# A change to a kernel

A Trainium2 kernel in raw Bass. Each change is traced through the code before it is run; then its result is given, and at the end why.

## The inputs

From the reference program:

~~~python
kernel_name = 'mk_conv_seq_d4_conv_nchw256_r4_36d872'
~~~

The reference program's inputs, by name, type and shape:

~~~text
x: float32 [4, 64, 16, 16]
L0_conv_Wq: float32 [32, 64]
L0_conv_bq: float32 [32]
L0_conv_Wk: float32 [32, 64]
L0_conv_bk: float32 [32]
L0_conv_Wv: float32 [64, 64]
L0_conv_bv: float32 [64]
L1_conv_Wf: float32 [8, 64]
L1_conv_bf: float32 [8]
L1_conv_Wg: float32 [8, 64]
L1_conv_bg: float32 [8]
L1_conv_Wh: float32 [64, 64]
L1_conv_bh: float32 [64]
L1_conv_gamma: float32 [1]
L2_conv_Wq: float32 [64, 64]
L2_conv_Wk: float32 [64, 64]
L2_conv_Wv: float32 [64, 64]
L2_conv_gamma: float32 [1]
L3_conv_gn_w: float32 [64]
L3_conv_gn_b: float32 [64]
L3_conv_qkv_w: float32 [192, 64]
L3_conv_qkv_b: float32 [192]
L3_conv_proj_w: float32 [64, 64]
L3_conv_proj_b: float32 [64]
L3_conv_gproj_w: float32 [64, 64]
L3_conv_gproj_b: float32 [64]
~~~

## The kernel

This version passes the check below. Parts that the changes do not touch are left out, as marked.

~~~python
from contextlib import ExitStack
import numpy as np
import concourse.bass as bass
from concourse import mybir
B, C, N = 4, 64, 256
PAIRS = 2
P = 128
HALF = N // 2
HID0 = 32
HID1 = 8
HEADS, HD = 8, 8
GROUP = 2
KINDS3 = 3
Q_LOW = (2, 3)
K_LOW = (1, 3)
QUAD = 32
MAXROW = KINDS3 * HD
HPG = P // QUAD
HALF_QUAD = QUAD // 2
V_GROUP = HPG * QUAD + HALF_QUAD
EPS = 1e-5
VALUES0 = 4
GROUPS = [
# ... lines 24 to 29 left out
COLS = ["b0", "b1", "bv0", "gamma1", "gamma2", "bq3", "bk3", "ones_rows",
        "gn_w", "gn_b", "proj_b", "gproj_b", "minus_ones_rows", "bv3"]
def places():
    at, where, spans = 0, {}, []
    for group in GROUPS:
        first = at
        for name, width in group:
            where[name] = (at, width)
            at += width
        spans.append((first, at))
    return where, spans, at
def conv_attention_chain(nc: bass.Bass, x: bass.AP, pack: bass.AP, out: bass.AP):
    f32, f32r = mybir.dt.float32, mybir.dt.float32r
    ALU, ACT, AX = mybir.AluOpType, mybir.ActivationFunctionType, mybir.AxisListType
# ... lines 44 to 46 left out
    R = range(PAIRS)
    UNITS = 4 * PAIRS
    with ExitStack() as ctx:
        def sb(name, shape, dt=f32):
            return ctx.enter_context(nc.sbuf_tensor(name, shape, dt))
        def pair_sb(name, shape, dt=f32):
            return [sb(f"{name}{p}", shape, dt) for p in R]
        def pair_sem(name):
            return [ctx.enter_context(nc.semaphore(f"{name}{p}")) for p in R]
        W = sb("W", [P, width])
        def w(name):
            a, n = where[name]
            return W[:, a:a + n]
        def col(name):
            a = where["cols"][0] + COLS.index(name)
            return W[:, a:a + 1]
        ident = w("ident")
        ident_r = sb("ident_r", [P, P], f32r)
# ... lines 65 to 67 left out
        X = pair_sb("X", [P, N])
# ... lines 69 to 71 left out
        V = pair_sb("V", [P, 2, P])
        VS = pair_sb("VS", [P, 2, P])
        NM = [[sb(f"NM{p}{b}", [P, 2]) for b in range(2)] for p in R]
        SUM = pair_sb("SUM", [P, 2, 2])
        RS = pair_sb("RS", [P, 2, 2])
        RB = pair_sb("RB", [P, N])
        ATT = pair_sb("ATT", [P, N])
        E = [[sb(f"E{p}{b}", [P, 2, N]) for b in range(2)] for p in R]
        ET = [[sb(f"ET{p}{b}", [P, 2, N]) for b in range(2)] for p in R]
        ST6 = pair_sb("ST6", [P, 6])
        MV = pair_sb("MV", [P, 2])
        GM = pair_sb("GM", [P, 9])
        half_pow = sb("half_pow", [P, 1])
        XN = pair_sb("XN", [P, N])
        QH, QL = pair_sb("QH", [P, N], f32r), pair_sb("QL", [P, N], f32r)
        KH, KL = pair_sb("KH", [P, N], f32r), pair_sb("KL", [P, N], f32r)
        sel = {k: sb(f"sel_{k}", [P, 2, HEADS, QUAD], f32r) for k in ("qh", "ql", "kh", "kl")}
        QKS = [sb(f"QKS{i}", [P, 2, N], f32r) for i in range(4)]
        QSA = [sb(f"QSA{i}", [P, N], f32r) for i in range(2)]
        NM3 = [sb(f"NM3{i}", [P, 2, HPG]) for i in range(2)]
        AUGW = [sb(f"AUGW{i}", [P, 2, P], f32r) for i in range(2)]
        E3 = [sb(f"E3{i}", [P, HPG, 2, N]) for i in range(3)]
        VA = pair_sb("VA", [P, 2 * 2 * 2, V_GROUP])
        OS = [sb(f"OS{i}", [P, 2, N]) for i in range(2)]
        R3 = [sb(f"R3{i}", [P, 4, HPG]) for i in range(2)]
        ON = sb("ON", [P, 2, 2, C])
        OT = sb("OT", [P, N])
        TB = [sb(f"TB{i}", [P, N]) for i in range(2)]
        RB3 = [sb(f"RB3{i}", [P, 2 * N // QUAD]) for i in range(2)]
        OB = [sb(f"OB{i}", [P, N]) for i in range(2)]
        Y = pair_sb("Y", [P, N])
        PS = [ctx.enter_context(nc.psum_tensor(f"PS{p}", [P, 2048], f32)) for p in R]
        bank_a = [PS[p][:, 0:512] for p in R]
        bank_b = [PS[p][:, 512:1024] for p in R]
        bank_c = [PS[p][:, 1024:1536] for p in R]
        bank_d = [PS[p][:, 1536:2048] for p in R]
# ... lines 108 to 110 left out
        t_late = PS[1][:, 1024:2048]
        row_bank = mix_bank[:, N:2 * N]
        k3_banks = [bank_b[0][:, 0:N], stack_bank[:, 0:N]]
        q3_banks = [bank_a[0][:, 0:N], stack_bank[:, N:2 * N]]
        v3_bank = mix_bank[:, 0:N]
        mean_banks = [stack_bank, mix_bank]
        out_banks = [stack_bank, bank_b[1]]
        x_loaded = pair_sem("x_loaded")
        w_loaded = [ctx.enter_context(nc.semaphore(f"w_loaded{g}")) for g in range(len(GROUPS))]
        prep_vector = ctx.enter_context(nc.semaphore("prep_vector"))
        ones_set = ctx.enter_context(nc.semaphore("ones_set"))
        idle_set = ctx.enter_context(nc.semaphore("idle_set"))
        prep_pool = ctx.enter_context(nc.semaphore("prep_pool"))
        q_made, k_made, v_made = pair_sem("q_made"), pair_sem("k_made"), pair_sem("v_made")
        q_out, k_out, v_out = pair_sem("q_out"), pair_sem("k_out"), pair_sem("v_out")
        a2_made = ctx.enter_context(nc.semaphore("a2_made"))
        a2_out = ctx.enter_context(nc.semaphore("a2_out"))
# ... lines 128 to 137 left out
        x_new = pair_sem("x_new")
        stat = pair_sem("stat")
        group_mean, rstd, xn_out, gfeat_made = (pair_sem(n) for n in
                                                ("group_mean", "rstd", "xn_out", "gfeat_made"))
        q_high, q_low, k_high, k_low = (pair_sem(n) for n in ("q_high", "q_low", "k_high", "k_low"))
        stacked, stack_out, scores3, maxima3, max_high, max_parts = (
            ctx.enter_context(nc.semaphore(n)) for n in
            ("stacked", "stack_out", "scores3", "maxima3", "max_high", "max_parts"))
        aug_made, aug_out, scores_t, exps3, mixed3 = (
            ctx.enter_context(nc.semaphore(n)) for n in
            ("aug_made", "aug_out", "scores_t", "exps3", "mixed3"))
        o_out, turned3, recips3, on_out = (
            ctx.enter_context(nc.semaphore(n))
            for n in ("o_out", "turned3", "recips3", "on_out"))
        blocks_turned, block_recips, blocks_divided, rows_back = (
            ctx.enter_context(nc.semaphore(n))
            for n in ("blocks_turned", "block_recips", "blocks_divided", "rows_back"))
        second_norm = ctx.enter_context(nc.semaphore("second_norm"))
        out_bias_made = ctx.enter_context(nc.semaphore("out_bias_made"))
        back_made, ot_out = (ctx.enter_context(nc.semaphore(n)) for n in ("back_made", "ot_out"))
        proj_made = pair_sem("proj_made")
        y_out, stored = pair_sem("y_out"), pair_sem("stored")
        def heads_of(p):
            return VA[p][:, :, 0:HPG * QUAD].rearrange("t y (j r) -> t y j r", r=QUAD)
        def weights_of(p, m, b, g, j):
            shift = HALF_QUAD * g if p == 1 else 0
            a = ((2 * m + b) * 2 + g) * V_GROUP + j * QUAD - shift
            return VA[p][:, :, :].rearrange("t y w -> t (y w)")[:, a:a + QUAD]
        def rows_of_maxima(u):
            return AUGW[u % 2][:, :, :].rearrange("q h (j r) -> q h j r", r=QUAD)
        def t_of(u, two):
            return t_late if two == 1 and u >= 6 else t_banks
        def mix_of(u):
            if u >= 4:
                return (bank_b[0], mix_bank)[u // 2 - 2][:, 0:N]
            return (stack_bank if 1 <= u <= 3 else mix_bank)[:, 0:N]
        def turned_bank(batch):
            return (stack_bank, turn_bank)[batch]
        def score_bank(two):
            return (s_low, s_high)[two]
        block = ctx.enter_context(nc.Block())
        @block.sync
        def _(sp):
            for p in R:
                sp.dma_start(X[p][:, :], x_pairs[p]).then_inc(x_loaded[p], 16)
            for g, (a, z) in enumerate(spans):
                if g not in (0, VALUES0):
                    sp.dma_start(W[:, a:z], pack[:, a:z]).then_inc(w_loaded[g], 16)
            for p in R:
                sp.wait_ge(y_out[p], 1)
                sp.dma_start(out_pairs[p], Y[p][:, :]).then_inc(stored[p], 16)
            for p in R:
                sp.wait_ge(stored[p], 16)
        ZEROED = 2 * PAIRS + len(sel) + 1
        PREPARED = ZEROED + PAIRS + 1 + 2 * KINDS3
        @block.gpsimd
        def _(pool):
            pool.memset(one_rows[:, :], 1.0).then_inc(ones_set, 1)
            for p in R:
                pool.memset(AUGW[p][:, :, :].bitcast(f32), 0.0).then_inc(prep_pool, 1)
                pool.memset(VA[p][:, :, :], 0.0).then_inc(prep_pool, 1)
            for k in sel:
                pool.memset(sel[k][:, :, :, :].bitcast(f32), 0.0).then_inc(prep_pool, 1)
            pool.memset(half_pow[:, :], -0.5).then_inc(prep_pool, 1)
            pool.wait_ge(prep_pool, ZEROED)
            for p in R:
                pool.memset(heads_of(p)[:, :, :, HD:HD + 1], 1.0)\
                    .then_inc(prep_pool, 1)
            pool.wait_ge(w_loaded[1], 16)
            pool.tensor_copy(ident_r[:, :], ident).then_inc(prep_pool, 1)
            fold = ident.rearrange("p (b h d) -> p b h d", b=2, d=HD)
            for side, low in (("q", Q_LOW), ("k", K_LOW)):
                for kind in range(KINDS3):
                    part = side + ("l" if kind in low else "h")
                    pool.tensor_copy(sel[part][:, :, :, kind * HD:(kind + 1) * HD], fold)\
                        .then_inc(prep_pool, 1)
            def group_rstd(p):
                pool.wait_ge(stat[p], (5, 6)[p])
                pool.tensor_tensor(GM[p][:, 3:4], GM[p][:, 2:3], half_pow[:, :], ALU.pow)\
                    .then_inc(rstd[p], 1)
            def parts_of_maxima(u):
                rows, maxima_u = rows_of_maxima(u), NM3[u % 2][:, :, :]
                pool.wait_ge(maxima3, 2 * u + 2)
                if u >= 2:
                    pool.wait_ge(aug_made, u - 1)
                pool.tensor_copy(rows[:, :, :, MAXROW], maxima_u).then_inc(max_high, 1)
                pool.wait_ge(max_high, u + 1)
                pool.tensor_tensor(rows[:, :, :, MAXROW + 1], maxima_u,
                                   rows[:, :, :, MAXROW].bitcast(f32), ALU.subtract)\
                    .then_inc(max_parts, 1)
            def second_factors():
                m = GM[1]
                pool.wait_ge(rstd[1], 1)
                pool.tensor_tensor(m[:, 4:5], m[:, 3:4], col("gn_w"), ALU.mult)\
                    .then_inc(second_norm, 1)
                pool.wait_ge(second_norm, 1)
                pool.tensor_scalar(m[:, 5:6], m[:, 8:9], m[:, 4:5], col("gn_b"), ALU.mult,
                                   ALU.subtract).then_inc(second_norm, 1)
            def second_normalised():
                m = GM[1]
                pool.wait_ge(second_norm, 2)
                pool.tensor_scalar(m[:, 6:7], MV[1][:, 0:1], m[:, 4:5], m[:, 5:6], ALU.mult,
                                   ALU.subtract).then_inc(second_norm, 1)
                pool.tensor_scalar(XN[1][:, :], X[1][:, :], m[:, 4:5], m[:, 5:6], ALU.mult,
                                   ALU.subtract).then_inc(xn_out[1], 1)
            group_rstd(0)
            group_rstd(1)
            second_factors()
            parts_of_maxima(0)
            second_normalised()
            for u in range(1, UNITS):
                parts_of_maxima(u)
        @block.tensor
        def _(pe):
            def keep_clock(n, bank):
                for _ in range(n):
                    pe.matmul(bank[:, 0:N], idle[:, 0:P], idle[:, :], start=True, stop=True)
            def idle_rows():
                for r, bank in ((2, bank_d[0]), (3, bank_d[1])):
                    rows = slice(r * QUAD, (r + 1) * QUAD)
                    pe.matmul(bank[:, 0:N], idle[rows, 0:P].bitcast(f32),
                              idle[rows, :].bitcast(f32), start=True, stop=True)
            def halves(t, rows, half):
                return t[rows, half * HALF:(half + 1) * HALF]
            def values(layer, tokens, p):
                if layer == 0:
                    pe.wait_ge(w_loaded[VALUES0], 16)
                bank = v3_bank if layer == 3 else bank_c[p][:, 0:N]
                if layer == 3 and p == 1:
                    pe.wait_ge(stat[1], 8)
                    pe.wait_ge(aug_out, 2)
                for half in range(2):
                    mm = pe.matmul(bank[:, half * P:(half + 1) * P],
                                   tokens[:, half * HALF:(half + 1) * HALF], w(f"wv{layer}"),
                                   start=True, stop=True)
                mm.then_inc(v_made[p], 1)
            def values1(p):
                if p == 0:
                    pe.wait_ge(ones_set, 1)
                for half in range(2):
                    to = bank_c[p][:, N + half * P:N + (half + 1) * P]
                    pe.matmul(to, one_rows[:, :], w("vb1"), start=True, stop=False)
                    mm = pe.matmul(to, X[p][:, half * HALF:(half + 1) * HALF], w("wv1"),
                                   start=False, stop=True)
                mm.then_inc(v_made[p], 1)
            def spread_reciprocals(layer, p):
                pe.wait_ge(recips[p], layer + 1)
                if layer == 0 and p == 1:
                    pe.wait_ge(rows_out[0], 1)
                elif layer == 2:
                    pe.wait_ge(rows_out[1 - p], 1 + p)
                for half in range(2):
                    at = p * N + half * HALF
                    for b in range(2):
                        mm = pe.matmul(bank_d[1][b * C:(b + 1) * C, at:at + HALF],
                                       RS[p][:, b, half:half + 1].broadcast_to([P, C]),
                                       ident, start=True, stop=True)
                mm.then_inc(rows_made[p], 1)
            def project(layer, p):
                if layer == 0:
# ... lines 298 to 309 left out
            def query_key_product():
                pe.wait_ge(w_loaded[2], 16)
                pe.matmul(bank_d[0][:, 0:P], w("nq2"), w("nk2"), start=True, stop=True)\
                    .then_inc(a2_made, 1)
            def out_bias_product():
                pe.wait_ge(w_loaded[3], 16)
                pe.matmul(bank_d[0][:, P:P + 1], w("wp3"), col("bv3"), start=True,
                          stop=True).then_inc(out_bias_made, 1)
            def score(layer, p):
                pe.wait_ge(q_out[p], layer + 1)
                if layer < 2:
                    pe.wait_ge(k_out[p], layer + 1)
                lhs = Qs[p]
                rhs = X[p] if layer == 2 else K0s[p]
                size = C if layer == 2 else QUAD
                for half in range(2):
                    for b in range(2):
                        rows = slice(b * size, (b + 1) * size)
                        bank = (bank_a, bank_b)[b][p]
                        mm = pe.matmul(bank[:, half * N:(half + 1) * N], halves(lhs, rows, half),
                                       rhs[rows, :], start=True, stop=True)
                        if half == 1:
                            mm.then_inc(scores[p], 1)
                    if layer == 0:
                        idle_rows()
            def turn(layer, b, p):
                bank = (bank_a, bank_b)[b][p]
                pe.wait_ge(exps[p], 2 * layer + b + 1)
                if layer == 0 and p == 0 and b == 0:
                    pe.wait_ge(w_loaded[1], 16)
                for m in range(2):
                    for n in range(2):
                        tp = pe.transpose(bank[:, m * N + n * HALF:m * N + (n + 1) * HALF],
                                          E[p][b][:, n, m * HALF:(m + 1) * HALF], ident)
                tp.then_inc(turned[p], 1)
            def mix(layer, p):
                pe.wait_ge(v_out[p], layer + 1)
                if layer != 1:
                    pe.wait_ge(turned_out[p], layer // 2 + 1)
                    pe.wait_ge(turned_out1[p], layer // 2 + 1)
                lhs, rhs = (VS[p], E[p]) if layer == 1 else (V[p], ET[p])
                for m in range(2):
                    for b in range(2):
                        mm = pe.matmul(bank_c[p][b * C:(b + 1) * C, 0:N],
                                       lhs[:, m, b * C:(b + 1) * C], rhs[b][:, m, :],
                                       start=(m == 0), stop=(m == 1))
                mm.then_inc(mixed[p], 1)
            def group_means(p):
                pe.wait_ge(stat[p], 2)
                if p == 1:
                    pe.wait_ge(v_out[0], 4)
                pe.matmul(mean_banks[p][:, 0:2], w("gavg"), MV[p][:, :], start=True, stop=True)\
                    .then_inc(group_mean[p], 1)
            def project3(p):
                if p == 0:
                    pe.wait_ge(w_loaded[3], 16)
                    pe.wait_ge(stat[0], 8)
                else:
                    pe.wait_ge(second_norm, 3)
                pe.matmul(mean_banks[p][:, 0:1], w("wg3"), GM[p][:, 6:7], start=True, stop=True)\
                    .then_inc(gfeat_made[p], 1)
                if p == 1:
                    return
                pe.wait_ge(xn_out[p], 1)
                pe.matmul(k3_banks[p], w("wk3"), XN[p][:, :], start=True, stop=True)\
                    .then_inc(k_made[p], 1)
                pe.matmul(q3_banks[p], w("wq3"), XN[p][:, :], start=True, stop=True)\
                    .then_inc(q_made[p], 1)
            def stack(u):
                p, b, g = u // 4, u // 2 % 2, u % 2
                if u == 0:
                    pe.wait_ge(prep_pool, PREPARED)
                else:
                    pe.wait_ge(stack_out, u)
                if u > 5:
                    pe.wait_ge(o_out, u - 4)
                if u == 4:
                    pe.wait_ge(q_low[1], 1)
                for i, side, hi, lo, high, low in ((1, "k", KH, KL, k_high, k_low),
                                                   (0, "q", QH, QL, q_high, q_low)):
                    if u % 4 == 0:
                        pe.wait_ge(high[p], 1)
                        pe.wait_ge(low[p], 1)
                    for part, t in (("h", hi), ("l", lo)):
                        lhs = sel[side + part][:, b, g * HPG:(g + 1) * HPG, :]
                        mm = pe.matmul(stack_bank[:, i * N:(i + 1) * N],
                                       lhs.rearrange("c h r -> c (h r)"), t[p][:, :],
                                       start=(part == "h"), stop=(part == "l"))
                mm.then_inc(stacked, 1)
            def score3(u, two):
                pe.wait_ge(stack_out, u + 1)
                if u > 0:
                    pe.wait_ge(maxima3, 2 * u - 1 + two)
                elif two == 1:
                    pe.wait_ge(x_new[1], 3)
                bank = score_bank(two)
                for half in range(2):
                    for j in (2 * two, 2 * two + 1):
                        rows = slice(j * QUAD, j * QUAD + MAXROW)
                        at = (j % 2) * 2 * N + half * N
                        mm = pe.matmul(bank[:, at:at + N],
                                       QKS[u % 4][rows, 0, half * HALF:(half + 1) * HALF],
                                       QKS[u % 4][rows, 1, :], start=True, stop=True)
                mm.then_inc(scores3, 1)
            def max_rows(u):
                pe.wait_ge(max_parts, u + 1)
                if u == 1:
                    pe.wait_ge(stat[1], 8)
                elif u > 1:
                    pe.wait_ge(o_out, 1)
                for half in range(2):
                    mm = pe.matmul(row_bank[:, half * HALF:(half + 1) * HALF],
                                   AUGW[u % 2][:, half, :], ident_r[:, :], start=True, stop=True)
                mm.then_inc(aug_made, 1)
            def score_t(u, two):
                pe.wait_ge(aug_out, u + 1)
                if u == 0 and two == 0:
                    pe.wait_ge(turned_out[1], 2)
                    pe.wait_ge(turned_out1[1], 2)
                elif u == 6 and two == 1:
                    pe.wait_ge(maxima3, 2 * UNITS)
                elif u == 7:
                    pe.wait_ge(exps3, 13 + two)
                else:
                    pe.wait_ge(exps3, 2 * u + two)
                for m in range(2):
                    for j in (2 * two, 2 * two + 1):
                        rows = slice(j * QUAD, (j + 1) * QUAD)
                        at = (j % 2) * 2 * N + m * N
                        mm = pe.matmul(t_of(u, two)[:, at:at + N],
                                       QKS[u % 4][rows, 1, m * HALF:(m + 1) * HALF],
                                       QSA[u % 2][rows, :], start=True, stop=True)
                mm.then_inc(scores_t, 1)
            def mix3(u):
                p, b, g = u // 4, u // 2 % 2, u % 2
                pe.wait_ge(exps3, 2 * u + 2)
                pe.wait_ge(v_out[p], 4)
                if u == 0:
                    pe.wait_ge(aug_out, 2)
                    pe.wait_ge(v_out[1], 4)
                elif u < 4:
                    pe.wait_ge(stack_out, u + 5)
                elif u == 4:
                    pe.wait_ge(maxima3, 2 * UNITS - 1)
                if u == 6:
                    pe.wait_ge(aug_out, UNITS)
                for m in range(2):
                    for j in range(HPG):
                        mm = pe.matmul(mix_of(u)[j * QUAD:(j + 1) * QUAD, :],
                                       weights_of(p, m, b, g, j), E3[u % 3][:, j, m, :],
                                       start=(m == 0 and (p == 0 or g == 0)),
                                       stop=(m == 1 and (p == 0 or g == 1)))
                mm.then_inc(mixed3, 1)
            def turn3(batch):
                pe.wait_ge(o_out, 4)
                if batch == 0:
                    pe.wait_ge(stack_out, UNITS)
                else:
                    pe.wait_ge(maxima3, 2 * UNITS - 1)
                for g in range(2):
                    for half in range(2):
                        at = (2 * g + half) * P
                        tp = pe.transpose(turned_bank(batch)[:, at:at + P],
                                          OS[batch][:, g, half * HALF:(half + 1) * HALF], ident)
                tp.then_inc(turned3, 1)
            def back3():
                pe.wait_ge(on_out, 2)
                for half in range(2):
                    tp = pe.transpose(stack_bank[:, half * HALF:(half + 1) * HALF],
                                      ON[:, half, :, :].rearrange("q b c -> q (b c)"), ident)
                tp.then_inc(back_made, 1)
            def out3():
                pe.wait_ge(ot_out, 1)
                pe.matmul(stack_bank[:, 0:N], w("wp3"), OT[:, :], start=True, stop=True)\
                    .then_inc(proj_made[0], 1)
            def out_rows(batch):
                p, b = divmod(batch, 2)
                pe.wait_ge(rows_back, batch - 1)
                pe.wait_ge(exps3, 2 * UNITS - 1)
                pe.matmul(out_banks[p][b * C:(b + 1) * C, 0:N], w("wp3_rows"), OB[b][:, :],
                          start=True, stop=True).then_inc(proj_made[p], 1)
            def project_second():
                pe.wait_ge(stack_out, 4)
                pe.wait_ge(xn_out[1], 1)
                pe.matmul(k3_banks[1], w("wk3"), XN[1][:, :], start=True, stop=True)\
                    .then_inc(k_made[1], 1)
                pe.matmul(q3_banks[1], w("wq3"), XN[1][:, :], start=True, stop=True)\
                    .then_inc(q_made[1], 1)
            pe.wait_ge(idle_set, 1)
            keep_clock(9, bank_d[0])
            project(0, 0)
            project(0, 1)
            keep_clock(1, bank_d[0])
            score(0, 0)
            score(0, 1)
            values(0, X[0], 0)
            values(0, X[1], 1)
            keep_clock(3, bank_d[0])
            turn(0, 0, 0)
            turn(0, 1, 0)
# ... lines 510 to 533 left out
            mix(2, 0)
            keep_clock(4, bank_b[0])
            turn(2, 0, 1)
            values(2, X[1], 1)
            group_means(0)
            turn(2, 1, 1)
            spread_reciprocals(2, 1)
            keep_clock(6, bank_b[0])
            project3(0)
            mix(2, 1)
            stack(0)
            values(3, XN[0], 0)
            score3(0, 0)
            score3(0, 1)
            stack(1)
            group_means(1)
            keep_clock(4, bank_b[1])
            score3(1, 0)
            stack(2)
            keep_clock(4, bank_b[1])
            score3(1, 1)
            max_rows(0)
            stack(3)
            score_t(0, 0)
            score3(2, 0)
            project3(1)
            project_second()
            score_t(0, 1)
            max_rows(1)
            score3(2, 1)
            values(3, XN[1], 1)
            score_t(1, 0)
            score3(3, 0)
            mix3(0)
            score_t(1, 1)
            score3(3, 1)
            max_rows(2)
            stack(4)
            score_t(2, 0)
            score3(4, 0)
            stack(5)
            score_t(2, 1)
            max_rows(3)
            score3(4, 1)
            mix3(1)
            score_t(3, 0)
            score3(5, 0)
            stack(6)
            max_rows(4)
            score_t(3, 1)
            score3(5, 1)
            mix3(2)
            score_t(4, 0)
            score3(6, 0)
            stack(7)
            max_rows(5)
            score_t(4, 1)
            score3(6, 1)
            mix3(3)
            score_t(5, 0)
            score3(7, 0)
            turn3(0)
            max_rows(6)
            score_t(5, 1)
            score3(7, 1)
            mix3(4)
            score_t(6, 0)
            score_t(6, 1)
            max_rows(7)
            mix3(5)
            score_t(7, 0)
            score_t(7, 1)
            mix3(6)
            turn3(1)
# ... lines 608 to 613 left out
        def _(act):
            def queries(layer, p):
                if layer == 0 and p == 0:
                    act.wait_ge(w_loaded[0], 16)
                act.wait_ge(q_made[p], layer + 1)
                if layer < 2:
                    rows = slice(0, 2 * HID0)
                    act.activation(Qs[p][rows, :], bank_a[p][rows, 0:N], ACT.Identity,
                                   bias=col(f"b{layer}")[rows, :]).then_inc(q_out[p], 1)
                else:
                    act.activation(Qs[p][:, :], bank_a[p][:, 0:N], ACT.Copy).then_inc(q_out[p], 1)
            def product_out():
                act.wait_ge(a2_made, 1)
                act.activation(A2[:, :], bank_d[0][:, 0:P], ACT.Copy).then_inc(a2_out, 1)
            def values_copy(layer, p):
                act.wait_ge(v_made[p], layer + 1)
                act.activation(V[p][:, :, :].rearrange("t h c -> t (h c)"), bank_c[p][:, 0:N],
                               ACT.Copy).then_inc(v_out[p], 1)
            def exponents(layer, b, p):
                bank = (bank_a, bank_b)[b][p]
                act.wait_ge(maxima[p], 2 * layer + b + 1)
                for half in range(2):
                    e = act.activation(E[p][b][:, half, :], bank[:, half * N:(half + 1) * N],
                                       ACT.Exp, bias=NM[p][b][:, half:half + 1],
                                       accum_out=SUM[p][:, b, half:half + 1])
                e.then_inc(exps[p], 1)
            def reciprocals_copy(layer, p):
                act.wait_ge(rows_made[p], layer // 2 + 1)
                act.activation(RB[p][:, :], bank_d[1][:, p * N:(p + 1) * N], ACT.Copy)\
                    .then_inc(rows_out[p], 1)
            def turned_copy(layer, p):
                act.wait_ge(turned[p], 2 * (layer // 2) + 1)
                act.activation(ET[p][0][:, :, :].rearrange("m h n -> m (h n)"), bank_a[p][:, :],
                               ACT.Copy).then_inc(turned_out[p], 1)
            def high_parts(p):
                act.wait_ge(k_made[p], 1)
                act.wait_ge(stat[p], (9, 7)[p])
                if p == 1:
                    act.wait_ge(q_made[1], 4)
                act.activation(KH[p][:, :], k3_banks[p], ACT.Identity, bias=GM[p][:, 2:3])\
                    .then_inc(k_high[p], 1)
                act.wait_ge(q_made[p], 4)
                act.activation(QH[p][:, :], q3_banks[p], ACT.Identity, bias=col("bq3"))\
                    .then_inc(q_high[p], 1)
            def values3(p):
                act.wait_ge(v_made[p], 4)
                if p == 0:
                    act.wait_ge(prep_pool, PREPARED)
                else:
                    act.wait_ge(aug_out, 2)
                act.activation(heads_of(p)[:, :, :, 0:HD],
                               v3_bank.rearrange("t (y j d) -> t y j d", j=HPG, d=HD),
                               ACT.Copy).then_inc(v_out[p], 1)
            def stack_copy(u):
                act.wait_ge(stacked, u + 1)
                if u >= 4:
                    act.wait_ge(scores_t, 2 * u - 6)
                act.activation(QKS[u % 4][:, :, :].rearrange("r i n -> r (i n)"), stack_bank[:, :],
                               ACT.Identity, bias=col("ones_rows")).then_inc(stack_out, 1)
            def exps_t(u, two):
                act.wait_ge(scores_t, 2 * u + two + 1)
                if u >= 3:
                    act.wait_ge(mixed3, u - 2)
                act.activation(
                    E3[u % 3][:, 2 * two:2 * two + 2, :, :].rearrange("k j m q -> k (j m q)"),
                    t_of(u, two)[:, :], ACT.Exp, scale=float(HD) ** -0.5).then_inc(exps3, 1)
            def o_copy(u):
                act.wait_ge(mixed3, u + 1)
                act.activation(OS[u // 2][:, u % 2, :], mix_of(u), ACT.Copy).then_inc(o_out, 1)
            def ot_copy():
                act.wait_ge(back_made, 1)
                act.activation(OT[:, :], stack_bank[:, 0:N], ACT.Copy).then_inc(ot_out, 1)
# ... lines 686 to 707 left out
            exponents(1, 0, 1)
            exponents(1, 1, 1)
            exponents(2, 0, 0)
            exponents(2, 1, 0)
            values_copy(2, 0)
            turned_copy(2, 0)
            queries(2, 1)
            reciprocals_copy(2, 0)
            exponents(2, 0, 1)
            exponents(2, 1, 1)
            turned_copy(2, 1)
            values_copy(2, 1)
            reciprocals_copy(2, 1)
            high_parts(0)
            stack_copy(0)
            values3(0)
            stack_copy(1)
            stack_copy(2)
            stack_copy(3)
            exps_t(0, 0)
            high_parts(1)
            exps_t(0, 1)
            values3(1)
            exps_t(1, 0)
            o_copy(0)
            exps_t(1, 1)
            stack_copy(4)
            exps_t(2, 0)
            stack_copy(5)
            exps_t(2, 1)
            o_copy(1)
            exps_t(3, 0)
            stack_copy(6)
            exps_t(3, 1)
            o_copy(2)
            exps_t(4, 0)
            stack_copy(7)
            exps_t(4, 1)
            o_copy(3)
            exps_t(5, 0)
            exps_t(5, 1)
            exps_t(6, 0)
            exps_t(6, 1)
            exps_t(7, 0)
            exps_t(7, 1)
            ot_copy()
        @block.vector
        def _(dve):
            dve.memset(idle[:, :].bitcast(f32), 0.0).then_inc(idle_set, 1)
            dve.wait_ge(w_loaded[0], 16)
            for i, name in enumerate(("bk3", "proj_b")):
                dve.scalar_tensor_tensor(feature_bias[:, i:i + 1], col("gproj_b"), 0.1, col(name),
                                         ALU.mult, ALU.add).then_inc(prep_vector, 1)
            def keys(layer, p):
                rows = slice(2 * HID0, 4 * HID0)
                dve.wait_ge(q_made[p], layer + 1)
                dve.tensor_scalar(K0s[p][:, :], bank_a[p][rows, 0:N], col(f"b{layer}")[rows, :],
                                  None, ALU.add).then_inc(k_out[p], 1)
            def row_maxima(layer, b, p):
                bank = (bank_a, bank_b)[b][p]
                dve.wait_ge(scores[p], 2 * layer + b + 1)
                dve.tensor_reduce(NM[p][b][:, :], bank.rearrange("r (h c) -> r h c", h=2), AX.X,
                                  ALU.max, negate=True).then_inc(maxima[p], 1)
            def reciprocals(layer, p):
                dve.wait_ge(exps[p], 2 * layer + 2)
                dve.reciprocal(RS[p][:, :, :], SUM[p][:, :, :]).then_inc(recips[p], 1)
            def scale_values(p):
                dve.wait_ge(v_made[p], 2)
                dve.wait_ge(recips[p], 2)
                dve.tensor_tensor(
                    VS[p].rearrange("t h (b c) -> t h b c", b=2),
                    bank_c[p][:, N:2 * N].rearrange("t (h b c) -> t h b c", h=2, b=2),
                    RS[p].rearrange("t b h -> t h b").unsqueeze(3).broadcast_to([P, 2, 2, C]),
                    ALU.mult).then_inc(v_out[p], 1)
            def turned_copy(layer, p):
                dve.wait_ge(turned[p], 2 * (layer // 2) + 2)
                dve.tensor_copy(ET[p][1][:, :, :].rearrange("m h n -> m (h n)"), bank_b[p][:, :])\
                    .then_inc(turned_out1[p], 1)
            def residual(layer, p):
                dve.wait_ge(mixed[p], layer + 1)
                if layer == 1:
                    dve.scalar_tensor_tensor(X[p][:, :], bank_c[p][:, 0:N], col("gamma1"),
                                             X[p][:, :], ALU.mult, ALU.add).then_inc(x_new[p], 1)
                    return
                dve.wait_ge(rows_out[p], layer // 2 + 1)
# ... lines 793 to 799 left out
            def small(p, n, ins):
                ins.then_inc(stat[p], 1)
                dve.wait_ge(stat[p], n)
            def statistics(p):
                dve.wait_ge(x_new[p], 3)
                small(p, 1, dve.bn_stats(ST6[p][:, :], X[p][:, :]))
                small(p, 2, dve.bn_aggr(MV[p][:, :], ST6[p][:, :]))
            def group_variance(p):
                m = GM[p]
                dve.wait_ge(group_mean[p], 1)
                if p == 1:
                    dve.tensor_copy(m[:, 8:9], mean_banks[1][:, 0:1]).then_inc(stat[1], 1)
                dve.tensor_tensor(m[:, 0:1], MV[p][:, 0:1], mean_banks[p][:, 0:1], ALU.subtract)\
                    .then_inc(stat[p], 1)
                small(p, 4 + p, dve.tensor_scalar(m[:, 7:8], mean_banks[p][:, 1:2], EPS, None,
                                                  ALU.add))
                small(p, 5 + p, dve.scalar_tensor_tensor(m[:, 2:3], m[:, 0:1], m[:, 0:1], m[:, 7:8],
                                                     ALU.mult, ALU.add))
            def normalise():
                p, m = 0, GM[0]
                dve.wait_ge(rstd[p], 1)
                small(p, 6, dve.tensor_tensor(m[:, 4:5], m[:, 3:4], col("gn_w"), ALU.mult))
                small(p, 7, dve.scalar_tensor_tensor(m[:, 5:6], mean_banks[p][:, 0:1], m[:, 4:5],
                                                     col("gn_b"), ALU.mult, ALU.subtract))
                dve.scalar_tensor_tensor(m[:, 6:7], MV[p][:, 0:1], m[:, 4:5], m[:, 5:6],
                                         ALU.mult, ALU.subtract).then_inc(stat[p], 1)
                dve.tensor_scalar(XN[p][:, :], X[p][:, :], m[:, 4:5], m[:, 5:6], ALU.mult,
                                  ALU.subtract).then_inc(xn_out[p], 1)
            def out_bias():
                dve.wait_ge(out_bias_made, 1)
                dve.wait_ge(prep_vector, 2)
                dve.tensor_tensor(feature_bias[:, 1:2], bank_d[0][:, P:P + 1],
                                  feature_bias[:, 1:2], ALU.add).then_inc(prep_vector, 1)
            def global_feature(p):
                m = GM[p]
                dve.wait_ge(gfeat_made[p], 1)
                if p == 0:
                    dve.wait_ge(prep_vector, 3)
                for column, i in ((2, 0), (1, 1)):
                    dve.scalar_tensor_tensor(m[:, column:column + 1], mean_banks[p][:, 0:1], 0.1,
                                             feature_bias[:, i:i + 1], ALU.mult, ALU.add)\
                        .then_inc(stat[p], 1)
            def low_queries(p):
                dve.wait_ge(q_high[p], 1)
                dve.scalar_tensor_tensor(QL[p][:, :], q3_banks[p], col("bq3"),
                                         QH[p][:, :].bitcast(f32), ALU.add, ALU.subtract)\
                    .then_inc(q_low[p], 1)
            def low_keys(p):
                dve.wait_ge(k_high[p], 1)
                if p == 1:
                    dve.wait_ge(q_high[1], 1)
                dve.scalar_tensor_tensor(KL[p][:, :], k3_banks[p], GM[p][:, 2:3],
                                         KH[p][:, :].bitcast(f32), ALU.add, ALU.subtract)\
                    .then_inc(k_low[p], 1)
            def maxima_of(u, two):
                dve.wait_ge(scores3, 2 * u + two + 1)
                if u >= 2:
                    dve.wait_ge(max_parts, u - 1)
                to = NM3[u % 2][:, :, 2 * two:2 * two + 2].rearrange("q h j -> q j h")
                dve.tensor_reduce(to, score_bank(two).rearrange("q (j h k) -> q j h k", j=2, h=2),
                                  AX.X, ALU.max, negate=True).then_inc(maxima3, 1)
            def add_max_rows(u):
                dve.wait_ge(aug_made, u + 1)
                if u >= 2:
                    dve.wait_ge(scores_t, 2 * u - 2)
                dve.scalar_tensor_tensor(QSA[u % 2][:, :], row_bank, col("minus_ones_rows"),
                                         QKS[u % 4][:, 0, :].bitcast(f32), ALU.add, ALU.add)\
                    .then_inc(aug_out, 1)
            def divide3(batch):
                dve.wait_ge(turned3, batch + 1)
                src = turned_bank(batch).rearrange("q (x j r) -> q x j r", x=4, r=QUAD)
                dve.reciprocal(R3[batch][:, :, :], src[:, :, :, HD]).then_inc(recips3, 1)
                dve.wait_ge(recips3, batch + 1)
                for g in range(2):
                    to = ON[:, :, batch, g * HPG * HD:(g + 1) * HPG * HD]
                    d = dve.tensor_tensor(
                        to.rearrange("q h (j d) -> q h j d", d=HD),
                        src[:, 2 * g:2 * g + 2, :, 0:HD],
                        R3[batch][:, 2 * g:2 * g + 2, :].unsqueeze(3)
                        .broadcast_to([P, 2, HPG, HD]), ALU.mult)
                d.then_inc(on_out, 1)
            def divide_rows(b):
                dve.wait_ge(mixed3, 6 + 2 * b)
                dve.transpose(TB[b][:, :], mix_of(5 + 2 * b)).then_inc(blocks_turned, 1)
                dve.wait_ge(blocks_turned, b + 1)
                blocks = TB[b].rearrange("q (x r) -> q x r", r=HALF_QUAD)
                dve.reciprocal(RB3[b][:, :], blocks[:, :, HD]).then_inc(block_recips, 1)
                dve.wait_ge(block_recips, b + 1)
                dve.tensor_tensor(blocks[:, :, 0:HD], blocks[:, :, 0:HD],
                                  RB3[b][:, :].unsqueeze(2).broadcast_to([P, 2 * N // QUAD, HD]),
                                  ALU.mult).then_inc(blocks_divided, 1)
                dve.wait_ge(blocks_divided, b + 1)
                dve.transpose(OB[b][:, :], TB[b][:, :]).then_inc(rows_back, 1)
            def result(p):
                dve.wait_ge(proj_made[p], p + 1)
                dve.scalar_tensor_tensor(Y[p][:, :], out_banks[p][:, 0:N],
                                         GM[p][:, 1:2], X[p][:, :], ALU.add, ALU.add)\
                    .then_inc(y_out[p], 1)
            keys(0, 0)
# ... lines 899 to 924 left out
            turned_copy(2, 0)
            out_bias()
            row_maxima(2, 0, 1)
            row_maxima(2, 1, 1)
            residual(2, 0)
            statistics(0)
            reciprocals(2, 1)
            group_variance(0)
            turned_copy(2, 1)
            normalise()
            global_feature(0)
            low_keys(0)
            low_queries(0)
            residual(2, 1)
            statistics(1)
            maxima_of(0, 0)
            group_variance(1)
            maxima_of(0, 1)
            maxima_of(1, 0)
            add_max_rows(0)
            maxima_of(1, 1)
            global_feature(1)
            maxima_of(2, 0)
            add_max_rows(1)
            maxima_of(2, 1)
            low_keys(1)
            low_queries(1)
            maxima_of(3, 0)
            add_max_rows(2)
            maxima_of(3, 1)
            maxima_of(4, 0)
            add_max_rows(3)
            maxima_of(4, 1)
            maxima_of(5, 0)
            add_max_rows(4)
            maxima_of(5, 1)
            maxima_of(6, 0)
# ... lines 962 to 973 left out
def packed(i):
    where, _, width = places()
    pack = np.zeros((P, width), np.float32)
    def put(name, t):
        a, n = where[name]
        pack[:t.shape[0], a:a + t.shape[1]] = t
    def both(name, wt):
        a, _ = where[name]
        for b in range(2):
            pack[b * C:(b + 1) * C, a + b * C:a + b * C + wt.shape[1]] = wt
    def column(name, v):
        pack[:, where["cols"][0] + COLS.index(name)] = v
# ... lines 986 to 1010 left out
    pack[0:1, where["vb1"][0]:where["vb1"][0] + P] = np.tile(i["L1_conv_bh"], 2)
    column("b0", np.concatenate([np.tile(i["L0_conv_bq"], 2), np.tile(i["L0_conv_bk"], 2)]))
# ... lines 1013 to 1016 left out
    column("bv0", np.tile(i["L0_conv_bv"], 2))
    column("gamma1", i["L1_conv_gamma"][0])
    column("gamma2", i["L2_conv_gamma"][0])
    column("bq3", np.tile(qkv_b[0:C], 2))
    column("bk3", np.tile(qkv_b[C:2 * C], 2))
    column("bv3", np.tile(qkv_b[2 * C:], 2))
    for name, v in (("gn_w", i["L3_conv_gn_w"]), ("gn_b", i["L3_conv_gn_b"]),
                    ("proj_b", i["L3_conv_proj_b"]), ("gproj_b", i["L3_conv_gproj_b"])):
        column(name, np.tile(v, 2))
    rows = np.arange(P)
# ... lines 1027 to 1032 left out
def kernel(**inputs):
    import concourse.bacc as bacc
    from concourse.bass_utils import run_bass_kernel_spmd
    inputs = {k: np.asarray(v) for k, v in inputs.items()}
    arrays = {"x": np.ascontiguousarray(inputs["x"]), "pack": packed(inputs)}
    nc = bacc.Bacc("TRN2", target_bir_lowering=False, num_devices=1)
    args = [nc.dram_tensor(n, a.shape, mybir.dt.from_np(a.dtype), kind="ExternalInput").ap()
            for n, a in arrays.items()]
    args.append(nc.dram_tensor("out", (B, C, 16, 16), mybir.dt.float32, kind="ExternalOutput").ap())
    conv_attention_chain(nc, *args)
    return run_bass_kernel_spmd(nc, [arrays], core_ids=[0]).results[0]["out"]
~~~

## The check

Each version is built for the chip and then run in the instruction-level simulator with its race detector on. The run must end, and the outputs must be finite and agree with the reference within bounds. A version can fail by a data race, a semaphore race, a deadlock, NaN or inf, wrong values, a read of memory that it has not written, or a refusal by the build. The simulator fills memory that was never written with NaN and refuses most reads of bytes that still belong to an earlier tile. The race detector takes semaphore waits and drains, with what follows from them, as order. Queue order serves between TensorE's matmuls and transposes, except in the row-tile case below; on another engine it does not order a compute instruction's write after an earlier compute instruction's read, whatever the distance. It also counts as data races, when nothing orders them, two engines on one PSUM bank and 32-partition quadrant, reads included; two matmuls from different row tiles of one tiling mode into one bank and quadrant; and two Pool instructions in which different Q7 cores both read or both write the same 16 partitions, the cores being counted from each operand's start partition. A wait on an engine's compute instruction covers its earlier compute instructions. Most reads of SBUF or PSUM bytes last written under another tensor's name are refused, padding included.

## Change 1, to the kernel above

~~~diff
--- before.py
+++ after.py
@@ -153,6 +153,9 @@
             ctx.enter_context(nc.semaphore(n))
             for n in ("blocks_turned", "block_recips", "blocks_divided", "rows_back"))
         second_norm = ctx.enter_context(nc.semaphore("second_norm"))
+        first_high, first_parts, first_rows, first_out = (
+            ctx.enter_context(nc.semaphore(n)) for n in
+            ("first_high", "first_parts", "first_rows", "first_out"))
         out_bias_made = ctx.enter_context(nc.semaphore("out_bias_made"))
         back_made, ot_out = (ctx.enter_context(nc.semaphore(n)) for n in ("back_made", "ot_out"))
         proj_made = pair_sem("proj_made")
@@ -215,9 +218,20 @@
                 pool.wait_ge(stat[p], (5, 6)[p])
                 pool.tensor_tensor(GM[p][:, 3:4], GM[p][:, 2:3], half_pow[:, :], ALU.pow)\
                     .then_inc(rstd[p], 1)
+            def parts_of_first():
+                rows, maxima_u = rows_of_maxima(0)[:, :, 0:2], NM3[0][:, :, 0:2]
+                pool.wait_ge(maxima3, 1)
+                pool.tensor_copy(rows[:, :, :, MAXROW], maxima_u).then_inc(first_high, 1)
+                pool.wait_ge(first_high, 1)
+                pool.tensor_tensor(rows[:, :, :, MAXROW + 1], maxima_u,
+                                   rows[:, :, :, MAXROW].bitcast(f32), ALU.subtract)\
+                    .then_inc(first_parts, 1)
             def parts_of_maxima(u):
-                rows, maxima_u = rows_of_maxima(u), NM3[u % 2][:, :, :]
+                heads = slice(2, HPG) if u == 0 else slice(0, HPG)
+                rows, maxima_u = rows_of_maxima(u)[:, :, heads], NM3[u % 2][:, :, heads]
                 pool.wait_ge(maxima3, 2 * u + 2)
+                if u == 0:
+                    pool.wait_ge(first_rows, 1)
                 if u >= 2:
                     pool.wait_ge(aug_made, u - 1)
                 pool.tensor_copy(rows[:, :, :, MAXROW], maxima_u).then_inc(max_high, 1)
@@ -241,6 +255,7 @@
                 pool.tensor_scalar(XN[1][:, :], X[1][:, :], m[:, 4:5], m[:, 5:6], ALU.mult,
                                    ALU.subtract).then_inc(xn_out[1], 1)
             group_rstd(0)
+            parts_of_first()
             group_rstd(1)
             second_factors()
             parts_of_maxima(0)
@@ -411,8 +426,17 @@
                                        QKS[u % 4][rows, 0, half * HALF:(half + 1) * HALF],
                                        QKS[u % 4][rows, 1, :], start=True, stop=True)
                 mm.then_inc(scores3, 1)
+            def max_rows_first():
+                pe.wait_ge(first_parts, 1)
+                pe.wait_ge(stat[1], 5)
+                for half in range(2):
+                    mm = pe.matmul(row_bank[:, half * HALF:(half + 1) * HALF],
+                                   AUGW[0][:, half, :], ident_r[:, :], start=True, stop=True)
+                mm.then_inc(first_rows, 1)
             def max_rows(u):
                 pe.wait_ge(max_parts, u + 1)
+                if u == 0:
+                    pe.wait_ge(first_out, 1)
                 if u == 1:
                     pe.wait_ge(stat[1], 8)
                 elif u > 1:
@@ -422,7 +446,10 @@
                                    AUGW[u % 2][:, half, :], ident_r[:, :], start=True, stop=True)
                 mm.then_inc(aug_made, 1)
             def score_t(u, two):
-                pe.wait_ge(aug_out, u + 1)
+                if u == 0 and two == 0:
+                    pe.wait_ge(first_out, 1)
+                else:
+                    pe.wait_ge(aug_out, u + 1)
                 if u == 0 and two == 0:
                     pe.wait_ge(turned_out[1], 2)
                     pe.wait_ge(turned_out1[1], 2)
@@ -549,16 +576,16 @@
             group_means(1)
             keep_clock(4, bank_b[1])
             score3(1, 0)
+            max_rows_first()
             stack(2)
-            keep_clock(4, bank_b[1])
             score3(1, 1)
+            score_t(0, 0)
             max_rows(0)
             stack(3)
-            score_t(0, 0)
             score3(2, 0)
             project3(1)
+            score_t(0, 1)
             project_second()
-            score_t(0, 1)
             max_rows(1)
             score3(2, 1)
             values(3, XN[1], 1)
@@ -723,10 +750,10 @@
             values3(0)
             stack_copy(1)
             stack_copy(2)
+            exps_t(0, 0)
             stack_copy(3)
-            exps_t(0, 0)
+            exps_t(0, 1)
             high_parts(1)
-            exps_t(0, 1)
             values3(1)
             exps_t(1, 0)
             o_copy(0)
@@ -858,12 +885,21 @@
                 to = NM3[u % 2][:, :, 2 * two:2 * two + 2].rearrange("q h j -> q j h")
                 dve.tensor_reduce(to, score_bank(two).rearrange("q (j h k) -> q j h k", j=2, h=2),
                                   AX.X, ALU.max, negate=True).then_inc(maxima3, 1)
+            def add_first_rows():
+                dve.wait_ge(first_rows, 1)
+                rows = slice(0, C)
+                dve.scalar_tensor_tensor(QSA[0][rows, :], row_bank[rows, :],
+                                         col("minus_ones_rows")[rows, :],
+                                         QKS[0][rows, 0, :].bitcast(f32), ALU.add, ALU.add)\
+                    .then_inc(first_out, 1)
             def add_max_rows(u):
+                rows = slice(C, P) if u == 0 else slice(0, P)
                 dve.wait_ge(aug_made, u + 1)
                 if u >= 2:
                     dve.wait_ge(scores_t, 2 * u - 2)
-                dve.scalar_tensor_tensor(QSA[u % 2][:, :], row_bank, col("minus_ones_rows"),
-                                         QKS[u % 4][:, 0, :].bitcast(f32), ALU.add, ALU.add)\
+                dve.scalar_tensor_tensor(QSA[u % 2][rows, :], row_bank[rows, :],
+                                         col("minus_ones_rows")[rows, :],
+                                         QKS[u % 4][rows, 0, :].bitcast(f32), ALU.add, ALU.add)\
                     .then_inc(aug_out, 1)
             def divide3(batch):
                 dve.wait_ge(turned3, batch + 1)
@@ -940,6 +976,7 @@
             maxima_of(0, 0)
             group_variance(1)
             maxima_of(0, 1)
+            add_first_rows()
             maxima_of(1, 0)
             add_max_rows(0)
             maxima_of(1, 1)
~~~

### Trace

1. The hunks in order.
 - Four new semaphores: `first_high`, `first_parts`, `first_rows`, `first_out`.
 - Pool: new `parts_of_first` (AUGW[0], NM3[0], heads 0:2). `parts_of_maxima(0)` is cut to heads 2:4 and gains a wait on `first_rows`.
 - Pool order: `parts_of_first()` goes between the two `group_rstd` calls.
 - PE: new `max_rows_first` (writes `row_bank`). `max_rows(0)` gains a wait on `first_out`.
 - PE: `score_t(0, 0)` waits on `first_out` instead of `aug_out`.
 - PE order: `max_rows_first` follows `score3(1, 0)`, one `keep_clock` goes, `score_t(0, 0)` precedes `max_rows(0)`, and `score_t(0, 1)` precedes `project_second`.
 - ACT order: `exps_t(0, 0)`, `stack_copy(3)`, `exps_t(0, 1)`, `high_parts(1)`.
 - DVE: new `add_first_rows` (partitions 0:64 of QSA[0]). `add_max_rows(0)` is cut to 64:128. `add_first_rows` goes after `maxima_of(0, 1)`.

2. Does `parts_of_first` read and write safely? `pool.wait_ge(maxima3, 1)` covers `maxima_of(0, 0)`, which wrote NM3[0] heads 0:2. `maxima_of(0, 1)` writes heads 2:4, which are disjoint bytes. The zeroing of AUGW[0] precedes the Pool wait for `ZEROED`. The subtract waits for `first_high` 1. NM3[0] is next rewritten by `maxima_of(2, 0)`, which waits `max_parts` 1, a later Pool increment that covers the first-head reads. All operands are SBUF and start at partition 0, so each core keeps its own 16 partitions. This closes.

3. Can Pool rewrite AUGW[0] under the first matmuls? `max_rows_first` reads all 128 stationary columns, including the MAXROW and MAXROW+1 columns of heads 2 and 3, still zero. `parts_of_maxima(0)` waits `first_rows` 1, attached to the second matmul, before writing them. The zeros and `ident_r` are covered by `prep_pool` at `PREPARED` in `stack(0)`. Closed by the `first_rows` wait.

4. Is `row_bank` free when `max_rows_first` writes it? `row_bank = mix_bank[:, N:2 * N]`, and `mean_banks[1]` is `mix_bank`. The values copy of pair 0 out of `v3_bank` finished before `group_means(1)`, through `v_out[0]` 4. `group_variance(1)` reads the mean in three instructions: counts 3 (`tensor_copy`), 4 (`tensor_tensor`) and 5 (`tensor_scalar`), after the two of `statistics(1)`. The sixth reads only GM. So `pe.wait_ge(stat[1], 5)` covers every reader, and this place closes.

5. Does `add_first_rows` order correctly with its neighbours? It waits `first_rows` 1. QKS[0] was copied before `score3(0, 0)` waited `stack_out` 1, earlier on PE, so it is ready. Its inputs are one PSUM tensor, one SBUF tensor and a pointer scalar, starting at partition 0; in `add_max_rows(0)` all start at partition 64. `max_rows(0)` overwrites `row_bank` only after `first_out` 1. `score_t(0, 0)` reads QSA[0] rows 0:64 for j = 0, 1, which are exactly those written. `score_t(0, 1)` reads rows 64:128 after `aug_out` 1. These close.

6. Is there a cycle? PE reaches `max_rows_first` after `score3(1, 0)` (`stack_out` 2, `maxima3` 1). DVE passes `group_variance(1)` from `group_means(1)`, and Pool passes `parts_of_first` on `maxima3` 1. PE then needs `stack_out` 2 for `stack(2)`, and `maxima3` 2 for `score3(1, 1)`, which DVE gives before `add_first_rows`. `score_t(0, 0)` lets ACT do `exps_t(0, 0)` and then `stack_copy(3)`. `stack(3)` and `score3(2, 0)` need `stack_out` 3, from `stack_copy(2)`, ahead of those. `score_t(0, 1)` needs `aug_out` 1 and `exps3` 1. `project_second` needs `stack_out` 4, from `stack_copy(3)`, before `exps_t(0, 1)` in ACT's order. `high_parts(1)` comes after both. No cycle appears.

7. What went with the moved wait of `score_t(0, 0)`? Before the change PE ran `max_rows(0)`, `stack(3)`, `score_t(0, 0)`, `score3(2, 0)`, `project3(1)`. There `pe.wait_ge(aug_out, 1)` stood before `project3(1)`, so the DVE read of `row_bank` was finished. After the change PE runs `score_t(0, 0)` (`first_out` 1), `max_rows(0)`, `stack(3)`, `score3(2, 0)`, `project3(1)`, and only then `score_t(0, 1)` with `aug_out` 1.

8. `project3(1)` writes `mean_banks[1][:, 0:1]`, that is `mix_bank` column 0 on the output partitions of `wg3`. `add_max_rows(0)` reads `row_bank[64:128, :]`, columns 256 to 511 of the same `mix_bank`, in quadrants 2 and 3. The definition of `mix_bank` is in left-out lines. `mix_bank[:, 0:N]` and `[:, N:2 * N]`, with N = 256, make 512 fp32, one 2 KiB bank if it is a bank view like the `bank_*` views. The waits of `max_rows(1)` on `stat[1]` 8 guard the same sharing. The Trainium skill's PSUM page says that a TensorE write and a VectorE read on one bank and quadrant collide even at disjoint columns.

9. Can any other wait before `project3(1)` cover `add_max_rows(0)`? The candidates are:
 - `max_rows(0)`: `max_parts` 1 and `first_out` 1, both before the read.
 - `stack(3)`: `stack_out` 3, from ACT's `stack_copy(2)`, which depends on `stacked` 3 only.
 - `score3(2, 0)`: `stack_out` 3 and `maxima3` 2·2−1+0 = 3. DVE order is `maxima_of(0, 0)` 1, `maxima_of(0, 1)` 2, `add_first_rows`, `maxima_of(1, 0)` 3, `add_max_rows(0)`, `maxima_of(1, 1)` 4. Count 3 falls just before the read.
 - `project3(1)`: `second_norm` 3, from Pool's `second_normalised`. Pool's chain waits `stat[1]` 6, `rstd[1]`, `second_norm` 1, `maxima3` 2, `first_rows` 1, `max_high` 1 and `second_norm` 2; none follows `aug_out`.
 Nothing orders the read before the write. In the other direction, `add_max_rows(0)` waits `aug_made` 1, from `max_rows(0)`, which is earlier than `project3(1)`, so the write is not ordered first either.

10. Remaining places. `max_rows(1)` comes after `score_t(0, 1)` and waits `stat[1]` 8, so its own write of `row_bank` is safe. The dropped `keep_clock(4, bank_b[1])` carried no wait. `project_second` after `score_t(0, 1)` still has its own `stack_out` 4. `exps_t(0, 1)` before `high_parts(1)` only moves reads within ACT. No second fault shows.

11. Weighing. The handoffs for the split rows are well guarded, but moving `score_t(0, 0)` to `first_out` removed the only wait that held `project3(1)` behind the DVE read of `mix_bank`. The missing order exists on every schedule, and a detector that goes by waits should report it whatever the timing. The values would probably still be right in the simulator, since the columns are disjoint. The forecast is a PSUM bank conflict between `project3(1)` and `add_max_rows(0)`; the small doubt is the unseen definition of `mix_bank`.

Verdict before the run: it fails with a data race (chance of passing: 6 in 100).

### Result

The version failed with a data race.

~~~text
PsumBankConflict: PSUM bank conflict (core 0): PE WRITE(PS0) and the earlier DVE READ(PS0) both use PSUM bank 2, partitions 64-95, and nothing orders them: the earlier instruction is DVE instruction #66 and engine PE is only synchronized with DVE instructions through #65.
Prior Instruction I-1072 : DVE TensorScalarPtr wait:S[aug_made]>=1 out=[dt.float32r@QSA0_set+16384:[[256, 64], [1, 256]]] in=[dt.float32@PS0_set+132352:[[2048, 64], [1, 256]], dt.float32@W_set+128140:[[2000, 64], [1, 1]], dt.float32@QKS0_set+32768:[[512, 64], [1, 256]]] op0=AluOpType.add reverse0=False op1=AluOpType.add reverse1=False apply_transpose=False is_tensor_scalar_addr=False is_scalar_tensor_tensor=True is_tensor_tensor_scan=False negate_second_output=False  update:S[aug_out]++1
Current Instruction I-435 :  PE Matmult wait:S[second_norm]>=3 out=[dt.float32@PS0_set+1024:[[2048, 128], [1, 1]]] in=[dt.float32@GM1_set+6:[[9, 128], [1, 1]], dt.float32@W_set+1552:[[2000, 128], [1, 128]]] start_tensor_calc=True stop_tensor_calc=True tile_size=(128, 128) tile_position=(0, 0)  update:S[gfeat_made1]++1
~~~

## Trying a fix

Steps 7 to 9 found it: `project3(1)` is PE I-435, waiting only `second_norm` 3, and `add_max_rows(0)` is DVE I-1072, instruction #66, while PE is synchronized through #65. `project3(1)` must itself wait for `aug_out` 1; that keeps the early `score_t(0, 0)`.

~~~diff
--- before.py
+++ after.py
@@ -382,4 +382,5 @@
                 else:
                     pe.wait_ge(second_norm, 3)
+                    pe.wait_ge(aug_out, 1)
                 pe.matmul(mean_banks[p][:, 0:1], w("wg3"), GM[p][:, 6:7], start=True, stop=True)\
                     .then_inc(gfeat_made[p], 1)
~~~

The wait puts the DVE read of `row_bank` before the write of `mean_banks[1]`. It adds no cycle: `add_max_rows(0)` needs `aug_made` 1 from `max_rows(0)` and `scores3` 3 from `score3(1, 0)`, both earlier on PE. Later uses of the bank keep their `stat[1]` 8 and `aug_out` 2 waits. The remaining risk is a second conflict hidden behind the first, perhaps through `t_banks`, whose definition is left out. Chance of passing: 92 in 100.

The patched version passed the check.

The run confirms that `pe.wait_ge(aug_out, 1)` cures the race and that neither a deadlock nor a second fault lay behind it; the patched version was not run on a chip. It adds only the order that was missing. What it gives up is the overlap of `project3(1)` with `add_max_rows(0)`; `score_t(0, 1)`, next on PE, waits for the same count anyway. The early `score_t(0, 0)` and the split rows stay. The try says that `project3(1)` must itself wait; placed after `score_t(0, 1)`, it would have the same order from the `aug_out` 1 wait there (not run).

## Why change 1 failed

The deciding rule, stated by the check and by the Trainium skill's PSUM page, is that two engines may not share a bank and quadrant unordered, even at disjoint columns. Before the change, the `aug_out` 1 wait of `score_t(0, 0)`, ahead of `project3(1)` on PE, gave that order. The PSUM page reports an error status and wrong data for a colliding read, so a run of the failing version on the chip could go wrong whenever the two overlap (not run).

The trace in hindsight. The forecast was right. Step 9 decided it: it took each wait before `project3(1)` in turn and found `maxima3` 3 one DVE instruction short of the read. Step 8 gave the shared bank and quadrants.

In step 10, "only moves reads within ACT" leaves out writes: `exps_t(0, 1)` also writes half of `E3[0]`, and `high_parts(1)` writes `KH[1]` and `QH[1]`. The conclusion drawn there held.

Step 8 rested on the left-out definition of `mix_bank`. The message settles it, placing both accesses in one bank of PS0. The patched version's pass supports steps 2 to 6, which closed the split of the first rows and found no cycle.

To carry over. When an instruction's wait is replaced by a weaker one, list the later instructions on that queue that relied on the old wait, and check what each reads and writes against the other engines' accesses; in PSUM, any access to the same bank and quadrant counts, reads and other columns included.
